# A change to a kernel

A Trainium2 kernel in raw Bass. Each change is traced through the code before it is run; then its result is given, and at the end why.

## The inputs

From the reference program:

~~~python
kernel_name = 'mk_flamingo_gated_d1_seqx_r8_ab13e3'
~~~

The reference program's inputs, by name, type and shape:

~~~text
x: float32 [16, 64, 128]
ctx_1024: float32 [16, 64, 128]
g_xattn: float32 [1]
g_ffn: float32 [1]
L0_xattn_Wk: float32 [128, 128]
L0_xattn_Wv: float32 [128, 128]
L0_xattn_bv: float32 [128]
L0_xattn_Wq: float32 [128, 128]
L0_xattn_bq: float32 [128]
L0_xattn_Wo: float32 [128, 128]
L0_xattn_bo: float32 [128]
L0_ffn_gate_w: float32 [8, 128]
L0_ffn_w1: float32 [512, 8, 128]
L0_ffn_b1: float32 [8, 512]
L0_ffn_w2: float32 [128, 8, 512]
L0_ffn_b2: float32 [8, 128]
~~~

## The kernel

This version passes the check below. Parts that the changes do not touch are left out, as marked.

~~~python
from contextlib import ExitStack
import concourse.bass as bass
from concourse import mybir
ALU = mybir.AluOpType
ACT = mybir.ActivationFunctionType
AX_X = mybir.AxisListType.X
F32, F16, BF16 = mybir.dt.float32, mybir.dt.float16, mybir.dt.bfloat16
I32, U32 = mybir.dt.int32, mybir.dt.uint32
P = 128
BATCH, SEQ = 16, 64
TOKENS = BATCH * SEQ
TILES = TOKENS // P
SIZES = [2, 2, 2, 2]
GROUPS = len(SIZES)
STARTS = [sum(SIZES[:g]) for g in range(GROUPS + 1)]
PIECES = [(0, 2), (2, 4), (4, 8)]
PARTS = 4
EXPERTS, TOP_K, FF = 8, 2, 512
BLOCKS = FF // P
SLOTS = TOP_K * TOKENS
SLOT_TILE = P
EDGES = TOKENS // SLOT_TILE
REGION = TOKENS + SLOT_TILE
PAD_ROW = EXPERTS * REGION
N_TILES = (SLOTS - EXPERTS) // SLOT_TILE + EXPERTS
CLOCK_START, CLOCK_ROWS = 6, 8
AHEAD = 8
LOADS = 4
LANES = 32
HID_PS, HIDS, XS = 3, 3, 3
LAG = 2
ROW = P + 2
TARGET, GATE = P, P + 1
NO_TARGET = 4 * SLOTS
EPS = 1e-5
WSCALE = 16.0
SCORE_SCALE = float(P) ** -0.5
(NORM_T, COPY_NORM_T, QUERIES, COPY_QUERIES, SCORES, MAXIMUM, EXPONENT, PROBS_T, COPY_PROBS_T, ATTEND, RESIDUAL, RSTD2,
 CENTRE, CENTRED_T, COPY_CENTRED_T, HIGH, ROUTE, CHOOSE, LOW, RANKS, EXP_LOGITS, TWICE, FILL, SEND) = range(24)
W1_HIGH = 24
VALUES, COPY_VALUES, NUMBERS = range(25, 28)
TIMES = [-1.2, -0.2, 2.2, 3.0, 4.0, 5.8, 5.2, 5.0, 7.2, 6.9, 9.2, 9.0,
         10.7, 10.8, 10.9, 11.7, 11.1, 14.4, 14.9, 15.5, 13.6, 15.7, 15.8, 15.9]
OFFSETS = [0, 2.7, 6.0, 8.7]
PART_TIMES = [[7.2, 14.1, 16.1, 23.1], [-12.0, 2.7], [2.3, 6.7], [6]]
ORDER = sorted([(TIMES[step] + OFFSETS[g], step, g) for step in range(24) for g in range(GROUPS)]
               + [(PART_TIMES[k][i], W1_HIGH + k, i) for k in range(len(PART_TIMES)) for i in range(len(PART_TIMES[k]))])
ORDER = [(step, g) for _, step, g in ORDER]
WQ, WK, WV, WOT, GATEW, BQ, BV, BO, GX, GF, B1 = 0, P, 2 * P, 3 * P, 4 * P, 4 * P + 8, 4 * P + 9, 4 * P + 10, 5 * P + 10, 5 * P + 11, 5 * P + 12
WCOLS = B1 + EXPERTS * BLOCKS
def gated_block(nc, x, ctx_t, wpack, b2, w1, w2, out):
    ctx = ExitStack()
    with ctx:
        def sb(name, shape, dt):
            return ctx.enter_context(nc.sbuf_tensor(name, shape, dt))
        def sem(name):
            return ctx.enter_context(nc.semaphore(name))
        rows_dram = nc.dram_tensor("dispatched", [PAD_ROW + SLOT_TILE, ROW], I32, kind="Internal").ap()
        results_dram = nc.dram_tensor("results", [SLOTS, P], F32, kind="Internal").ap()
        ident = sb("ident", [P, P], F32)
        ident16 = sb("ident16", [P, P], F16)
        before = sb("before", [P, P], BF16)
        ones = sb("ones", [P, P], BF16)
        iota_i = sb("iota_i", [P, EXPERTS], I32)
        region_i = sb("region_i", [P, EXPERTS], I32)
        region = sb("region", [P, EXPERTS], F32)
        target = sb("target", [P, TILES, TOP_K], I32)
        pad_rows = sb("pad_rows", [P, ROW], I32)
        pad_from = sb("pad_from", [1, EXPERTS], I32)
# ... lines 70 to 78 left out
        x_sb = sb("x_sb", [P, TILES, P], F32)
        ctx_sb = sb("ctx_sb", [P, TOKENS], F32)
        wp = sb("wp", [P, WCOLS], F32)
# ... lines 82 to 84 left out
        w1_hi = sb("w1_hi", [P, EXPERTS, FF], F16)
        w1_lo = sb("w1_lo", [P, EXPERTS, FF], F16)
        b2_16 = sb("b2_16", [P, P], F16)
        fused = sb("fused", [P, 3 * P + 1], F32)
        tanhs = sb("tanhs", [P, 2], F32)
        gelu_first = sb("gelu_first", [P, 2], F32)
        out_bias = sb("out_bias", [P, P], F32)
        x_bias = sb("x_bias", [P, TILES, P], F32)
        stats = sb("stats", [P, TILES, 6], F32)
        meanvar = sb("meanvar", [P, TILES, 2], F32)
        var_eps = sb("var_eps", [P, TILES], F32)
# ... lines 96 to 104 left out
        rden = sb("rden", [P, TILES], F32)
        neg_x1 = sb("neg_x1", [P, TILES, P], F32)
        stats2 = sb("stats2", [P, TILES, 6], F32)
        meanvar2 = sb("meanvar2", [P, TILES, 2], F32)
        var_eps2 = sb("var_eps2", [P, TILES], F32)
        rstd2 = sb("rstd2", [P, TILES], F32)
        centred = sb("centred", [P, TILES, P], F32)
        centred_t = sb("centred_t", [P, TOKENS], F32)
        logits = sb("logits", [P, TILES, EXPERTS], F32)
        sorted_l = sb("sorted_l", [P, TILES, EXPERTS], F32)
        index = sb("index", [P, TILES, EXPERTS], U32)
        choice = sb("choice", [P, TILES, TOP_K, EXPERTS], F32)
        chosen = sb("chosen", [P, TILES, EXPERTS], BF16)
        shifted = sb("shifted", [P, TILES, EXPERTS], F32)
        exps = sb("exps", [P, TILES, EXPERTS], F32)
        exp_sum = sb("exp_sum", [P, TILES], F32)
        exp_rec = sb("exp_rec", [P, TILES], F32)
        gate_scale = sb("gate_scale", [P, 1], F32)
        place = sb("place", [P, TILES, EXPERTS], F32)
        place_k = sb("place_k", [P, TILES, TOP_K, EXPERTS], F32)
        slot_f = sb("slot_f", [P, TILES, TOP_K], F32)
        slot = sb("slot", [P, TOP_K * TILES], U32)
        rows = sb("rows", [P, TILES, TOP_K, ROW], I32)
        counts = sb("counts", [P, EXPERTS], F32)
        over = sb("over", [P, EXPERTS, EDGES], F32)
# ... lines 130 to 148 left out
        bank = [ctx.enter_context(nc.psum_tensor(f"bank{i}", [P, 512], F32)) for i in range(8)]
        v_bank = [bank[1], bank[5]]
        once = bank[0]
        xnt_bank = bank[4]
        q_bank = bank[7]
        turn = [bank[1], bank[5]]
        probs_bank = [bank[2], bank[6]]
        score = [bank[3], bank[0]]
        LOGIT = max(SIZES) * P
        RANK, COUNT = LOGIT + max(SIZES) * EXPERTS, 0
# ... lines 159 to 162 left out
        POOL_CHUNK = 1
        ld_x, ld_ctx, ld_w = [sem(f"ld_x{i}") for i in range(len(PIECES))], sem("ld_ctx"), sem("ld_w")
        ld_b, ld_w1, ld_w2 = sem("ld_b"), sem("ld_w1"), sem("ld_w2")
        pool_set, ident_ok, probs_zero, consts = sem("pool_set"), sem("ident_ok"), sem("probs_zero"), sem("consts")
        dve_set, ones_ok, pads_set, iotas, eps_added = sem("dve_set"), sem("ones_ok"), sem("pads_set"), sem("iotas"), sem("eps_added")
        zeroed = sem("zeroed")
        fused_ps, fused_ok, tanh_ok = sem("fused_ps"), sem("fused_ok"), sem("tanh_ok")
        bias_ok, xbias_ok = sem("bias_ok"), sem("xbias_ok")
        dve = sem("dve")
        var_ok, rstd_ok, xn_ok = sem("var_ok"), sem("rstd_ok"), sem("xn_ok")
        v_ps, v_ok, v_ones = sem("v_ps"), sem("v_ok"), sem("v_ones")
        xnt_ps, xnt_ok, q_ps, q_ok = sem("xnt_ps"), sem("xnt_ok"), sem("q_ps"), sem("q_ok")
        s_ps, sub_ok, prob_ok = sem("s_ps"), sem("sub_ok"), sem("prob_ok")
        pt_ps, pt_ok, o_ps = sem("pt_ps"), sem("pt_ok"), sem("o_ps")
        var2_ok, rstd2_ok, centred_ok = sem("var2_ok"), sem("rstd2_ok"), sem("centred_ok")
        ct_ps, ct_ok, logit_ps = sem("ct_ps"), sem("ct_ok"), sem("logit_ps")
        chosen_ok, rank_ps, shift_ok, exps_ok = sem("chosen_ok"), sem("rank_ps"), sem("shift_ok"), sem("exps_ok")
        hi_ok, lo_ok, twice_ok, row_ok = sem("hi_ok"), sem("lo_ok"), sem("twice_ok"), sem("row_ok")
        group_done = sem("group_done")
        sent, issued = sem("sent"), sem("issued")
        padded, pads_ok, filled = sem("padded"), sem("pads_ok"), sem("filled")
        count_ps, table_ok = sem("count_ps"), sem("table_ok")
# ... lines 185 to 189 left out
        ld_res, out_ok, pool_summed, pool_out_ok, stored = [sem(f"ld_res{i}") for i in range(len(chunks))], sem("out_ok"), sem("pool_summed"), sem("pool_out_ok"), sem("stored")
# ... lines 191 to 193 left out
        HALF = TILES // 2
        def experts_of(i):
            return slice(i * EXPERTS // PARTS, (i + 1) * EXPERTS // PARTS)
        def group(g):
            return slice(STARTS[g], STARTS[g + 1])
        def tiles_of(g):
            return range(STARTS[g], STARTS[g + 1])
        def tokens(g):
            return slice(STARTS[g] * P, STARTS[g + 1] * P)
        def table_values(engine, table, largest, t):
            return nc.values_load_multi_w_load_instructions(
                table[0:1, t:min(t + LOADS, N_TILES)], engines=[engine.engine], min_val=0, max_val=largest,
                skip_runtime_bounds_check_because="VectorE clamps the table to these bounds")[1]
# ... lines 207 to 214 left out
        def _(sp):
# ... lines 216 to 239 left out
            for i, q in enumerate(chunks):
                if i == POOL_CHUNK:
                    sp.wait_ge(pool_out_ok, 1)
                else:
                    sp.wait_ge(out_ok, i + 1 - (i > POOL_CHUNK))
                sp.dma_start(out_view[:, q, :], out_sb[:, q, :]).then_inc(stored, 16)
            sp.wait_ge(stored, 16 * len(chunks))
        def send(pool, g):
            pool.wait_ge(row_ok, g + 1)
            pool.wait_ge(twice_ok, g + 1)
            for t in tiles_of(g):
                for k in range(TOP_K):
                    j = TOP_K * t + k
                    pool.indirect_dma_start(rows_dram, bass.IndirectOffsetOnAxis(ap=slot[:, j:j + 1], axis=0),
                                            rows[:, t, k, :], None).then_inc(sent, 16)
        @block.gpsimd
        def _(pool):
            pool.memset(ident[:], 0.0).then_inc(pool_set, 1)
            pool.memset(minus_half[:], -0.5).then_inc(pool_set, 1)
            pool.wait_ge(pool_set, 2)
# ... lines 260 to 280 left out
            def root(to, with_eps, variance, power):
                nonlocal sums
                sums += 1
                pool.tensor_scalar(with_eps, variance, EPS, None, ALU.add).then_inc(eps_added, 1)
                pool.wait_ge(eps_added, sums)
                return pool.tensor_tensor(to, with_eps, power, ALU.pow)
            for i, (a, b) in enumerate(PIECES):
                h = slice(a, b)
                pool.wait_ge(var_ok, i + 1)
                root(rstd[:, h], var_eps[:, h], meanvar[:, h, 1], minus_half[:, h]).then_inc(rstd_ok, 1)
            pool.wait_ge(bias_ok, 1)
            pool.tensor_tensor(x_bias[:], out_bias[:, None, :].to_broadcast((P, TILES, P)), x_sb[:], ALU.subtract).then_inc(xbias_ok, 1)
            pool.wait_ge(pool_set, 9)
            pool.engine_nop().then_inc(consts, 1)
            pool.memset(pad_rows[:], 0).then_inc(pool_set, 1)
            pool.wait_ge(pool_set, 10)
            pool.memset(pad_rows[:, TARGET:TARGET + 1], NO_TARGET).then_inc(pads_set, 1)
            def rstd_of(g):
                pool.wait_ge(var2_ok, g + 1)
                root(rstd2[:, group(g)], var_eps2[:, group(g)], meanvar2[:, group(g), 1], minus_half[:, group(g)]).then_inc(rstd2_ok, 1)
            for step, g in ORDER:
                if step == RSTD2:
                    rstd_of(g)
                elif step == SEND:
                    send(pool, g)
            pool.engine_nop().then_inc(issued, 1)
            limit = pool.to_reg(SLOTS - 1)
            for t in range(N_TILES):
# ... lines 309 to 318 left out
        def _(act):
# ... lines 320 to 324 left out
            act.activation(fused[:, 0:P], once[:, 0:P], ACT.Copy)
            act.wait_ge(tanh_ok, 1)
            act.activation(fused[:, P:2 * P], once[:, P:2 * P], ACT.Copy, scale=tanhs[:, 0:1])
            act.activation(fused[:, 2 * P:3 * P + 1], once[:, 2 * P:3 * P + 1], ACT.Copy).then_inc(fused_ok, 1)
            def copy_values(h):
                act.wait_ge(v_ps, h + 1)
                act.activation(v_sb[:, h * HALF:(h + 1) * HALF, 0:P], v_bank[h][:, :].rearrange("p (t d) -> p t d", d=P),
                               ACT.Copy).then_inc(v_ok, 1)
            def copy_nt(g):
                act.wait_ge(xnt_ps, g + 1)
                act.activation(xn_t[:, tokens(g)], xnt_bank[:, 0:SIZES[g] * P], ACT.Copy).then_inc(xnt_ok, 1)
            def copy_q(g):
                act.wait_ge(q_ps, g + 1)
                act.activation(q_t[:, tokens(g)], q_bank[:, 0:SIZES[g] * P], ACT.Identity,
                               bias=fused[:, 2 * P:2 * P + 1]).then_inc(q_ok, 1)
# ... lines 340 to 347 left out
            def copy_pt(g):
                act.wait_ge(pt_ps, g + 1)
                act.activation(p_t[:, tokens(g)], probs_bank[g % 2][:, 0:SIZES[g] * P], ACT.Copy).then_inc(pt_ok, 1)
            def centre(g):
                act.wait_ge(var2_ok, g + 1)
                for t in tiles_of(g):
                    m = act.activation(centred[:, t, :], neg_x1[:, t, :], ACT.Identity, bias=meanvar2[:, t, 0:1], scale=-1.0)
                m.then_inc(centred_ok, 1)
            def copy_ct(g):
                act.wait_ge(ct_ps, g + 1)
                act.activation(centred_t[:, tokens(g)], turn[g % 2][:, 0:SIZES[g] * P], ACT.Copy).then_inc(ct_ok, 1)
            def high_part(g):
                act.wait_ge(rstd2_ok, g + 1)
                for t in tiles_of(g):
                    act.activation(row_parts[:, t, 0, 0:P], centred[:, t, :], ACT.Copy,
                                   scale=rstd2[:, t:t + 1]).then_inc(hi_ok, 1)
            def second_rows(g):
                act.wait_ge(lo_ok, g + 1)
                act.activation(row_parts[:, group(g), 1, 0:2 * P], row_parts[:, group(g), 0, 0:2 * P], ACT.Copy).then_inc(twice_ok, 1)
            def exp_logits(g):
                act.wait_ge(shift_ok, g + 1)
                act.activation(exps[:, group(g), :], shifted[:, group(g), :], ACT.Exp).then_inc(exps_ok, 1)
            def weights_hi(to, at, loaded_all, made, i):
                act.wait_ge(loaded_all, 16)
                q = experts_of(i)
                act.activation(to[:, q], at[:, q], ACT.Copy, scale=WSCALE).then_inc(made, 1)
            for step, g in ORDER:
# ... lines 375 to 383 left out
                    copy_pt(g)
                elif step == CENTRE:
                    centre(g)
                elif step == COPY_CENTRED_T:
                    copy_ct(g)
                elif step == HIGH:
                    high_part(g)
                elif step == EXP_LOGITS:
# ... lines 392 to 415 left out
        def _(pe):
            def keep_clock(to, times):
                for _ in range(times):
                    pe.matmul(to, ones[:], ones[:, None, :].to_broadcast((P, 4, P)), start=True, stop=True)
# ... lines 420 to 424 left out
            pe.matmul(ps[:, 0:P], wp[:, WQ:WQ + P], wp[:, WK:WK + P], start=True, stop=True)
            pe.matmul(ps[:, P:2 * P], wp[:, WV:WV + P], wp[:, WOT:WOT + P], start=True, stop=True)
            pe.matmul(ps[:, 2 * P:2 * P + 1], wp[:, WK:WK + P], wp[:, BQ:BQ + 1], start=True, stop=True)
            pe.matmul(ps[:, 2 * P + 1:3 * P + 1], out_bias[:], wp[:, WOT:WOT + P], start=True, stop=True).then_inc(fused_ps, 1)
            def values(h):
                if h == 0:
                    pe.wait_ge(ld_ctx, 16)
                    pe.wait_ge(fused_ok, 1)
                for j in range(HALF):
                    t = h * HALF + j
                    mm = pe.matmul(v_bank[h][:, j * P:(j + 1) * P], ctx_sb[:, t * P:(t + 1) * P], fused[:, P:2 * P],
                                   start=True, stop=True)
                mm.then_inc(v_ps, 1)
            def norm_t(g):
                pe.wait_ge(xn_ok, STARTS[g + 1])
                if g:
                    pe.wait_ge(xnt_ok, g)
                for j in range(SIZES[g]):
                    mm = pe.transpose(xnt_bank[:, j * P:(j + 1) * P], xn[:, STARTS[g] + j, :], ident[:])
                mm.then_inc(xnt_ps, 1)
# ... lines 445 to 451 left out
                          start=True, stop=True).then_inc(q_ps, 1)
            def scores(g):
                pe.wait_ge(q_ok, g + 1)
                if g >= 2:
                    pe.wait_ge(var2_ok, g - 1)
                for j in range(SIZES[g]):
                    for h in range(2):
                        at = (STARTS[g] + j) * P + h * SEQ
                        mm = pe.matmul(score[g % 2][h * SEQ:(h + 1) * SEQ, j * SEQ:(j + 1) * SEQ],
                                       q_t[:, at:at + SEQ], ctx_sb[:, at:at + SEQ],
                                       start=True, stop=True)
                mm.then_inc(s_ps, 1)
            def probs_t(g):
                pe.wait_ge(prob_ok, 2 * (g + 1))
                if g >= 2:
                    pe.wait_ge(pt_ok, g - 1)
                for j in range(SIZES[g]):
                    mm = pe.transpose(probs_bank[g % 2][:, j * P:(j + 1) * P], probs[:, STARTS[g] + j, :], ident[:])
                mm.then_inc(pt_ps, 1)
            def attend(g):
                pe.wait_ge(pt_ok, g + 1)
                if g == 0:
                    pe.wait_ge(v_ones, 1)
                if g < 2:
                    pe.wait_ge(v_ok, g + 1)
                for j in range(SIZES[g]):
                    mm = pe.matmul(score[g % 2][:, j * (P + 1):(j + 1) * (P + 1)], p_t[:, (STARTS[g] + j) * P:(STARTS[g] + j + 1) * P],
                                   v_sb[:, STARTS[g] + j, :], start=True, stop=True)
                mm.then_inc(o_ps, 1)
            def centred_turn(g):
                pe.wait_ge(centred_ok, g + 1)
                if g >= 2:
                    pe.wait_ge(group_done, g - 1)
                for j in range(SIZES[g]):
                    mm = pe.transpose(turn[g % 2][:, j * P:(j + 1) * P], centred[:, STARTS[g] + j, :], ident[:])
                mm.then_inc(ct_ps, 1)
            def route(g):
                pe.wait_ge(ct_ok, g + 1)
                for j in range(SIZES[g]):
                    at = LOGIT + j * EXPERTS
                    mm = pe.matmul(turn[g % 2][:, at:at + EXPERTS], centred_t[:, (STARTS[g] + j) * P:(STARTS[g] + j + 1) * P],
                                   wp[:, GATEW:GATEW + EXPERTS], start=True, stop=True)
                mm.then_inc(logit_ps, 1)
            def ranks(g):
                pe.wait_ge(chosen_ok, g + 1)
                if g == 0:
                    pe.wait_ge(consts, 1)
                for j in range(SIZES[g]):
                    t = STARTS[g] + j
                    at = RANK + j * EXPERTS
                    mm = pe.matmul(turn[g % 2][:, at:at + EXPERTS], before[:], chosen[:, t, :], start=True, stop=t == 0)
                    for u in range(t):
                        mm = pe.matmul(turn[g % 2][:, at:at + EXPERTS], ones[:], chosen[:, u, :], start=False, stop=u == t - 1)
                mm.then_inc(rank_ps, 1)
            pe.wait_ge(ident_ok, 1)
            for step, g in ORDER:
                if step == VALUES:
# ... lines 509 to 516 left out
                    probs_t(g)
                elif step == ATTEND:
                    attend(g)
                elif step == CENTRED_T:
                    centred_turn(g)
                elif step == ROUTE:
                    route(g)
                elif step == RANKS:
# ... lines 525 to 574 left out
        def _(v):
            done = 0
            def then(instruction):
                nonlocal done
                instruction.then_inc(dve, 1)
                done += 1
                return done
            v.memset(b2_in[:], 0.0).then_inc(zeroed, 1)
            v.memset(ones[:], 1.0).then_inc(ones_ok, 1)
            v.memset(v_sb[:, :, P:P + 1], 1.0).then_inc(v_ones, 1)
            v.wait_ge(ld_w, 16)
            v.tensor_copy(out_bias[:], wp[:, BV:BV + 1].to_broadcast((P, P))).then_inc(dve_set, 1)
            def normalise(i):
                v.wait_ge(rstd_ok, i + 1)
                for t in range(*PIECES[i]):
                    v.tensor_scalar(xn[:, t, :], x_sb[:, t, :], meanvar[:, t, 0:1], rstd[:, t:t + 1],
                                    ALU.subtract, ALU.mult).then_inc(xn_ok, 1)
# ... lines 592 to 603 left out
            n = then(v.tensor_tensor(out_bias[:], fused[:, 2 * P + 1:3 * P + 1], wp[:, BO:BO + P], ALU.add))
            v.wait_ge(dve, n)
            v.wait_ge(tanh_ok, 1)
            then(v.tensor_copy(gate_scale[:], tanhs[:, 1:2]))
            v.tensor_scalar(out_bias[:], out_bias[:], tanhs[:, 0:1], None, ALU.mult).then_inc(bias_ok, 1)
            normalise(len(PIECES) - 1)
            def bias_low():
                v.wait_ge(b2hi_ok, 1)
                low = slice(LANES, 2 * LANES)
                v.scalar_tensor_tensor(b2_16[low, :], b2_in[low, :], WSCALE, b2_16[low, :], ALU.mult, ALU.subtract).then_inc(b2_ok, 1)
            def numbers():
                v.wait_ge(iotas, 6)
                n = then(v.tensor_scalar(lane_at[:], lane_i[:], LANES - 0.5, -float(LANES), ALU.is_gt, ALU.mult))
                then(v.tensor_copy(region[:], region_i[:]))
                then(v.tensor_copy(tile_no[:], tile_i[:]))
                then(v.tensor_copy(edge[:], edge_i[:]))
                then(v.tensor_copy(rows[:, :, :, TARGET], target[:]))
                v.wait_ge(dve, n)
                n = then(v.tensor_tensor(lane[:, 0:1], lane_at[:], lane_i[:], ALU.add))
                v.wait_ge(dve, n)
            def score_max(g):
                s = score[g % 2][:, 0:SIZES[g] * SEQ].rearrange("p (j s) -> p j s", j=SIZES[g])
                v.wait_ge(s_ps, g + 1)
                n = then(v.tensor_reduce(s_max[:, group(g)], s, AX_X, ALU.max))
                v.wait_ge(dve, n)
                v.tensor_tensor(s_sub[:, group(g), :], s, s_max[:, group(g), None].to_broadcast((P, SIZES[g], SEQ)),
                                ALU.subtract).then_inc(sub_ok, 1)
            def residual(g):
                attended = score[g % 2][:, 0:SIZES[g] * (P + 1)].rearrange("p (j c) -> p j c", j=SIZES[g])
                v.wait_ge(o_ps, g + 1)
                n = then(v.reciprocal(rden[:, group(g)], attended[:, :, P]))
                v.wait_ge(dve, n)
                v.wait_ge(xbias_ok, 1)
                for j in range(SIZES[g]):
                    t = STARTS[g] + j
                    n = then(v.scalar_tensor_tensor(neg_x1[:, t, :], attended[:, j, 0:P], rden[:, t:t + 1],
                                                    x_bias[:, t, :], ALU.mult, ALU.add))
                v.wait_ge(dve, n)
                for t in tiles_of(g):
                    n = then(v.bn_stats(stats2[:, t, :], neg_x1[:, t, :]))
                v.wait_ge(dve, n)
                for t in tiles_of(g):
                    m = v.bn_aggr(meanvar2[:, t, :], stats2[:, t, :])
                m.then_inc(var2_ok, 1)
            def choose(g):
                v.wait_ge(logit_ps, g + 1)
                v.wait_ge(rstd2_ok, g + 1)
                n = then(v.tensor_tensor(logits[:, group(g), :], turn[g % 2][:, LOGIT:LOGIT + SIZES[g] * EXPERTS].rearrange(
                    "p (j e) -> p j e", j=SIZES[g]), rstd2[:, group(g), None].to_broadcast((P, SIZES[g], EXPERTS)), ALU.mult))
                v.wait_ge(dve, n)
                for t in tiles_of(g):
                    n = then(v.max(sorted_l[:, t, :], logits[:, t, :]))
                v.wait_ge(dve, n)
                for t in tiles_of(g):
                    n = then(v.max_index(index[:, t, :], sorted_l[:, t, :], logits[:, t, :]))
                v.tensor_tensor(shifted[:, group(g), :], sorted_l[:, group(g), :],
                                sorted_l[:, group(g), 0:1].to_broadcast((P, SIZES[g], EXPERTS)), ALU.subtract).then_inc(shift_ok, 1)
                v.wait_ge(dve, n)
                n = then(v.tensor_tensor(choice[:, group(g), :, :], iota_i[:, None, None, :].to_broadcast((P, SIZES[g], TOP_K, EXPERTS)),
                                         index[:, group(g), 0:TOP_K, None].to_broadcast((P, SIZES[g], TOP_K, EXPERTS)), ALU.is_equal))
                v.wait_ge(dve, n)
                v.tensor_tensor(chosen[:, group(g), :], choice[:, group(g), 0, :], choice[:, group(g), 1, :],
                                ALU.add).then_inc(chosen_ok, 1)
            def low_parts(g):
                for t in tiles_of(g):
# ... lines 669 to 672 left out
            def fill_rows_of(g):
                v.wait_ge(exps_ok, g + 1)
                n = then(v.tensor_reduce(exp_sum[:, group(g)], exps[:, group(g), :], AX_X, ALU.add))
                v.wait_ge(dve, n)
                n = then(v.reciprocal(exp_rec[:, group(g)], exp_sum[:, group(g)]))
                v.wait_ge(dve, n)
                then(v.scalar_tensor_tensor(rows[:].bitcast(F32)[:, group(g), :, GATE], exps[:, group(g), 0:TOP_K], gate_scale[:, 0:1],
                                            exp_rec[:, group(g), None].to_broadcast((P, SIZES[g], TOP_K)), ALU.mult, ALU.mult))
                v.wait_ge(rank_ps, g + 1)
                v.tensor_tensor(place[:, group(g), :], turn[g % 2][:, RANK:RANK + SIZES[g] * EXPERTS].rearrange("p (j e) -> p j e", j=SIZES[g]),
                                region[:, None, :].to_broadcast((P, SIZES[g], EXPERTS)), ALU.add).then_inc(group_done, 1)
                v.wait_ge(group_done, g + 1)
                n = then(v.tensor_tensor(place_k[:, group(g), :, :], choice[:, group(g), :, :],
                                         place[:, group(g), None, :].to_broadcast((P, SIZES[g], TOP_K, EXPERTS)), ALU.mult))
                v.wait_ge(dve, n)
                n = then(v.tensor_reduce(slot_f[:, group(g), :], place_k[:, group(g), :, :], AX_X, ALU.add))
                v.wait_ge(dve, n)
                v.tensor_copy(slot[:, TOP_K * STARTS[g]:TOP_K * STARTS[g + 1]],
                              slot_f[:, group(g), :].rearrange("p t k -> p (t k)")).then_inc(row_ok, 1)
            def weights_lo(to, at, hi, hi_made, made_lo, i):
                q = experts_of(i)
                v.wait_ge(hi_made, i + 1)
                v.scalar_tensor_tensor(to[:, q, :], at[:, q, :], WSCALE, hi[:, q, :], ALU.mult, ALU.subtract).then_inc(made_lo, 1)
            for step, g in ORDER:
# ... lines 697 to 699 left out
                    score_max(g)
                elif step == RESIDUAL:
                    residual(g)
                elif step == CHOOSE:
                    choose(g)
                elif step == LOW:
                    low_parts(g)
                elif step == FILL:
                    fill_rows_of(g)
            v.wait_ge(count_ps, 1)
            n = then(v.tensor_copy(counts[:], xnt_bank[:, COUNT:COUNT + EXPERTS]))
            v.wait_ge(dve, n)
            v.tensor_tensor(pad_from[:], counts[0:1, :], region[0:1, :], ALU.add).then_inc(pads_ok, 1)
            n = then(v.tensor_tensor(over[:], counts[:, :, None].to_broadcast((P, EXPERTS, EDGES)), edge[:], ALU.is_gt))
            v.wait_ge(dve, n)
            n = then(v.tensor_reduce(n_tiles[:], over[:], AX_X, ALU.add))
            v.wait_ge(dve, n)
# ... lines 717 to 763 left out
def kernel(**inputs):
# ... lines 765 to 783 left out
    args = [nc.dram_tensor(name, value.shape, mybir.dt.from_np(value.dtype), kind="ExternalInput").ap()
            for name, value in arrays.items()]
    out = nc.dram_tensor("out", (TOKENS, P), F32, kind="ExternalOutput").ap()
# ... lines 787 to 790 left out
~~~

## The check

Each version is built for the chip and then run in the instruction-level simulator with its race detector on. The run must end, and the outputs must be finite and agree with the reference within bounds. A version can fail by a data race, a semaphore race, a deadlock, NaN or inf, wrong values, a read of memory that it has not written, or a refusal by the build. The simulator fills memory that was never written with NaN and refuses most reads of bytes that still belong to an earlier tile.

## Change 1, to the kernel above

~~~diff
--- before.py
+++ after.py
@@ -35,17 +35,42 @@
 EPS = 1e-5
 WSCALE = 16.0
 SCORE_SCALE = float(P) ** -0.5
-(NORM_T, COPY_NORM_T, QUERIES, COPY_QUERIES, SCORES, MAXIMUM, EXPONENT, PROBS_T, COPY_PROBS_T, ATTEND, RESIDUAL, RSTD2,
- CENTRE, CENTRED_T, COPY_CENTRED_T, HIGH, ROUTE, CHOOSE, LOW, RANKS, EXP_LOGITS, TWICE, FILL, SEND) = range(24)
-W1_HIGH = 24
-VALUES, COPY_VALUES, NUMBERS = range(25, 28)
-TIMES = [-1.2, -0.2, 2.2, 3.0, 4.0, 5.8, 5.2, 5.0, 7.2, 6.9, 9.2, 9.0,
-         10.7, 10.8, 10.9, 11.7, 11.1, 14.4, 14.9, 15.5, 13.6, 15.7, 15.8, 15.9]
-OFFSETS = [0, 2.7, 6.0, 8.7]
-PART_TIMES = [[7.2, 14.1, 16.1, 23.1], [-12.0, 2.7], [2.3, 6.7], [6]]
-ORDER = sorted([(TIMES[step] + OFFSETS[g], step, g) for step in range(24) for g in range(GROUPS)]
-               + [(PART_TIMES[k][i], W1_HIGH + k, i) for k in range(len(PART_TIMES)) for i in range(len(PART_TIMES[k]))])
-ORDER = [(step, g) for _, step, g in ORDER]
+(NORM_T, COPY_NORM_T, QUERIES, COPY_QUERIES, SCORES, MAXIMUM, EXPONENT, PROBS_T, COPY_PROBS_T, ATTEND,
+ RESIDUAL, X1_T, COPY_X1_T, STATS, RSTD2, CENTRE, ROUTE, CHOOSE, EXP_LOGITS, RANKS, HIGH, LOW, FILL, TWICE,
+ SEND_FIRST, SEND_SECOND, VALUES, COPY_VALUES, W1_HIGH, NUMBERS) = range(30)
+TIMES = {
+    ATTEND: [14.4, 21.9, 28.8, 31.1],
+    CENTRE: [17.4, 25.7, 31.5, 35.6],
+    CHOOSE: [20.1, 26.6, 32.8, 36.4],
+    COPY_NORM_T: [8.2, 10.0, 19.5, 22.4],
+    COPY_PROBS_T: [13.9, 20.5, 28.3, 30.6],
+    COPY_QUERIES: [9.4, 14.4, 21.9, 23.8],
+    COPY_VALUES: [13.3, 20.9],
+    COPY_X1_T: [17.0, 25.3, 31.2, 34.5],
+    EXPONENT: [11.7, 18.8, 26.4, 29.3],
+    EXP_LOGITS: [21.5, 27.9, 34.1, 37.8],
+    FILL: [22.0, 28.5, 35.4, 38.8],
+    HIGH: [18.1, 27.1, 33.3, 36.8],
+    LOW: [18.9, 27.9, 34.1, 37.7],
+    MAXIMUM: [11.0, 16.9, 24.6, 25.3],
+    NORM_T: [7.5, 9.3, 15.6, 21.0],
+    NUMBERS: [11.6],
+    PROBS_T: [13.2, 19.9, 27.2, 30.1],
+    QUERIES: [8.7, 13.7, 20.4, 23.0],
+    RANKS: [21.6, 27.9, 34.1, 37.8],
+    RESIDUAL: [15.3, 23.0, 29.7, 32.0],
+    ROUTE: [19.3, 25.8, 31.8, 35.0],
+    RSTD2: [17.0, 25.7, 32.2, 35.7],
+    SCORES: [10.0, 15.1, 22.6, 24.8],
+    SEND_FIRST: [23.2, 29.6, 36.7, 41.8],
+    SEND_SECOND: [26.7, 33.2, 39.2, 44.3],
+    STATS: [16.1, 23.9, 30.5, 34.7],
+    TWICE: [19.8, 28.7, 34.9, 38.4],
+    VALUES: [10.5, 16.6],
+    W1_HIGH: [14.9, 16.0, 22.8, 24.3],
+    X1_T: [16.2, 24.0, 30.6, 32.9],
+}
+ORDER = [(step, g) for _, step, g in sorted((TIMES[step][g], step, g) for step in TIMES for g in range(len(TIMES[step])))]
 WQ, WK, WV, WOT, GATEW, BQ, BV, BO, GX, GF, B1 = 0, P, 2 * P, 3 * P, 4 * P, 4 * P + 8, 4 * P + 9, 4 * P + 10, 5 * P + 10, 5 * P + 11, 5 * P + 12
 WCOLS = B1 + EXPERTS * BLOCKS
 def gated_block(nc, x, ctx_t, wpack, b2, w1, w2, out):
@@ -63,7 +88,8 @@
         ones = sb("ones", [P, P], BF16)
         iota_i = sb("iota_i", [P, EXPERTS], I32)
         region_i = sb("region_i", [P, EXPERTS], I32)
-        region = sb("region", [P, EXPERTS], F32)
+        region = sb("region", [1, EXPERTS], F32)
+        region_row = sb("region_row", [P, max(SIZES), EXPERTS], BF16)
         target = sb("target", [P, TILES, TOP_K], I32)
         pad_rows = sb("pad_rows", [P, ROW], I32)
         pad_from = sb("pad_from", [1, EXPERTS], I32)
@@ -85,11 +111,11 @@
         w1_hi = sb("w1_hi", [P, EXPERTS, FF], F16)
         w1_lo = sb("w1_lo", [P, EXPERTS, FF], F16)
         b2_16 = sb("b2_16", [P, P], F16)
-        fused = sb("fused", [P, 3 * P + 1], F32)
+        fused = sb("fused", [P, 3 * P + 1 + EXPERTS], F32)
+        mean_out = sb("mean_out", [P, P], F32)
         tanhs = sb("tanhs", [P, 2], F32)
         gelu_first = sb("gelu_first", [P, 2], F32)
         out_bias = sb("out_bias", [P, P], F32)
-        x_bias = sb("x_bias", [P, TILES, P], F32)
         stats = sb("stats", [P, TILES, 6], F32)
         meanvar = sb("meanvar", [P, TILES, 2], F32)
         var_eps = sb("var_eps", [P, TILES], F32)
@@ -109,8 +135,7 @@
         var_eps2 = sb("var_eps2", [P, TILES], F32)
         rstd2 = sb("rstd2", [P, TILES], F32)
         centred = sb("centred", [P, TILES, P], F32)
-        centred_t = sb("centred_t", [P, TOKENS], F32)
-        logits = sb("logits", [P, TILES, EXPERTS], F32)
+        x1_t = sb("x1_t", [P, TOKENS], F32)
         sorted_l = sb("sorted_l", [P, TILES, EXPERTS], F32)
         index = sb("index", [P, TILES, EXPERTS], U32)
         choice = sb("choice", [P, TILES, TOP_K, EXPERTS], F32)
@@ -119,11 +144,8 @@
         exps = sb("exps", [P, TILES, EXPERTS], F32)
         exp_sum = sb("exp_sum", [P, TILES], F32)
         exp_rec = sb("exp_rec", [P, TILES], F32)
-        gate_scale = sb("gate_scale", [P, 1], F32)
-        place = sb("place", [P, TILES, EXPERTS], F32)
         place_k = sb("place_k", [P, TILES, TOP_K, EXPERTS], F32)
-        slot_f = sb("slot_f", [P, TILES, TOP_K], F32)
-        slot = sb("slot", [P, TOP_K * TILES], U32)
+        slot = sb("slot", [P, TILES, TOP_K], U32)
         rows = sb("rows", [P, TILES, TOP_K, ROW], I32)
         counts = sb("counts", [P, EXPERTS], F32)
         over = sb("over", [P, EXPERTS, EDGES], F32)
@@ -167,7 +189,7 @@
         dve_set, ones_ok, pads_set, iotas, eps_added = sem("dve_set"), sem("ones_ok"), sem("pads_set"), sem("iotas"), sem("eps_added")
         zeroed = sem("zeroed")
         fused_ps, fused_ok, tanh_ok = sem("fused_ps"), sem("fused_ok"), sem("tanh_ok")
-        bias_ok, xbias_ok = sem("bias_ok"), sem("xbias_ok")
+        bias_ok, mean_set, region_set = sem("bias_ok"), sem("mean_set"), sem("region_set")
         dve = sem("dve")
         var_ok, rstd_ok, xn_ok = sem("var_ok"), sem("rstd_ok"), sem("xn_ok")
         v_ps, v_ok, v_ones = sem("v_ps"), sem("v_ok"), sem("v_ones")
@@ -175,10 +197,10 @@
         s_ps, sub_ok, prob_ok = sem("s_ps"), sem("sub_ok"), sem("prob_ok")
         pt_ps, pt_ok, o_ps = sem("pt_ps"), sem("pt_ok"), sem("o_ps")
         var2_ok, rstd2_ok, centred_ok = sem("var2_ok"), sem("rstd2_ok"), sem("centred_ok")
-        ct_ps, ct_ok, logit_ps = sem("ct_ps"), sem("ct_ok"), sem("logit_ps")
+        x1_ok, x1t_ps, x1t_ok, logit_ps = sem("x1_ok"), sem("x1t_ps"), sem("x1t_ok"), sem("logit_ps")
         chosen_ok, rank_ps, shift_ok, exps_ok = sem("chosen_ok"), sem("rank_ps"), sem("shift_ok"), sem("exps_ok")
         hi_ok, lo_ok, twice_ok, row_ok = sem("hi_ok"), sem("lo_ok"), sem("twice_ok"), sem("row_ok")
-        group_done = sem("group_done")
+        placed = sem("placed")
         sent, issued = sem("sent"), sem("issued")
         padded, pads_ok, filled = sem("padded"), sem("pads_ok"), sem("filled")
         count_ps, table_ok = sem("count_ps"), sem("table_ok")
@@ -244,14 +266,15 @@
                     sp.wait_ge(out_ok, i + 1 - (i > POOL_CHUNK))
                 sp.dma_start(out_view[:, q, :], out_sb[:, q, :]).then_inc(stored, 16)
             sp.wait_ge(stored, 16 * len(chunks))
-        def send(pool, g):
+        def send(pool, g, k):
             pool.wait_ge(row_ok, g + 1)
-            pool.wait_ge(twice_ok, g + 1)
+            if k == 0:
+                pool.wait_ge(lo_ok, g + 1)
+            else:
+                pool.wait_ge(twice_ok, g + 1)
             for t in tiles_of(g):
-                for k in range(TOP_K):
-                    j = TOP_K * t + k
-                    pool.indirect_dma_start(rows_dram, bass.IndirectOffsetOnAxis(ap=slot[:, j:j + 1], axis=0),
-                                            rows[:, t, k, :], None).then_inc(sent, 16)
+                pool.indirect_dma_start(rows_dram, bass.IndirectOffsetOnAxis(ap=slot[:, t, k:k + 1], axis=0),
+                                        rows[:, t, k, :], None).then_inc(sent, 16)
         @block.gpsimd
         def _(pool):
             pool.memset(ident[:], 0.0).then_inc(pool_set, 1)
@@ -288,8 +311,6 @@
                 h = slice(a, b)
                 pool.wait_ge(var_ok, i + 1)
                 root(rstd[:, h], var_eps[:, h], meanvar[:, h, 1], minus_half[:, h]).then_inc(rstd_ok, 1)
-            pool.wait_ge(bias_ok, 1)
-            pool.tensor_tensor(x_bias[:], out_bias[:, None, :].to_broadcast((P, TILES, P)), x_sb[:], ALU.subtract).then_inc(xbias_ok, 1)
             pool.wait_ge(pool_set, 9)
             pool.engine_nop().then_inc(consts, 1)
             pool.memset(pad_rows[:], 0).then_inc(pool_set, 1)
@@ -301,8 +322,10 @@
             for step, g in ORDER:
                 if step == RSTD2:
                     rstd_of(g)
-                elif step == SEND:
-                    send(pool, g)
+                elif step == SEND_FIRST:
+                    send(pool, g, 0)
+                elif step == SEND_SECOND:
+                    send(pool, g, 1)
             pool.engine_nop().then_inc(issued, 1)
             limit = pool.to_reg(SLOTS - 1)
             for t in range(N_TILES):
@@ -325,7 +348,7 @@
             act.activation(fused[:, 0:P], once[:, 0:P], ACT.Copy)
             act.wait_ge(tanh_ok, 1)
             act.activation(fused[:, P:2 * P], once[:, P:2 * P], ACT.Copy, scale=tanhs[:, 0:1])
-            act.activation(fused[:, 2 * P:3 * P + 1], once[:, 2 * P:3 * P + 1], ACT.Copy).then_inc(fused_ok, 1)
+            act.activation(fused[:, 2 * P:], once[:, 2 * P:3 * P + 1 + EXPERTS], ACT.Copy).then_inc(fused_ok, 1)
             def copy_values(h):
                 act.wait_ge(v_ps, h + 1)
                 act.activation(v_sb[:, h * HALF:(h + 1) * HALF, 0:P], v_bank[h][:, :].rearrange("p (t d) -> p t d", d=P),
@@ -353,9 +376,9 @@
                 for t in tiles_of(g):
                     m = act.activation(centred[:, t, :], neg_x1[:, t, :], ACT.Identity, bias=meanvar2[:, t, 0:1], scale=-1.0)
                 m.then_inc(centred_ok, 1)
-            def copy_ct(g):
-                act.wait_ge(ct_ps, g + 1)
-                act.activation(centred_t[:, tokens(g)], turn[g % 2][:, 0:SIZES[g] * P], ACT.Copy).then_inc(ct_ok, 1)
+            def copy_x1t(g):
+                act.wait_ge(x1t_ps, g + 1)
+                act.activation(x1_t[:, tokens(g)], turn[g % 2][:, 0:SIZES[g] * P], ACT.Copy).then_inc(x1t_ok, 1)
             def high_part(g):
                 act.wait_ge(rstd2_ok, g + 1)
                 for t in tiles_of(g):
@@ -366,7 +389,10 @@
                 act.activation(row_parts[:, group(g), 1, 0:2 * P], row_parts[:, group(g), 0, 0:2 * P], ACT.Copy).then_inc(twice_ok, 1)
             def exp_logits(g):
                 act.wait_ge(shift_ok, g + 1)
-                act.activation(exps[:, group(g), :], shifted[:, group(g), :], ACT.Exp).then_inc(exps_ok, 1)
+                act.wait_ge(rstd2_ok, g + 1)
+                for t in tiles_of(g):
+                    m = act.activation(exps[:, t, :], shifted[:, t, :], ACT.Exp, scale=rstd2[:, t:t + 1])
+                m.then_inc(exps_ok, 1)
             def weights_hi(to, at, loaded_all, made, i):
                 act.wait_ge(loaded_all, 16)
                 q = experts_of(i)
@@ -384,8 +410,8 @@
                     copy_pt(g)
                 elif step == CENTRE:
                     centre(g)
-                elif step == COPY_CENTRED_T:
-                    copy_ct(g)
+                elif step == COPY_X1_T:
+                    copy_x1t(g)
                 elif step == HIGH:
                     high_part(g)
                 elif step == EXP_LOGITS:
@@ -425,16 +451,20 @@
             pe.matmul(ps[:, 0:P], wp[:, WQ:WQ + P], wp[:, WK:WK + P], start=True, stop=True)
             pe.matmul(ps[:, P:2 * P], wp[:, WV:WV + P], wp[:, WOT:WOT + P], start=True, stop=True)
             pe.matmul(ps[:, 2 * P:2 * P + 1], wp[:, WK:WK + P], wp[:, BQ:BQ + 1], start=True, stop=True)
-            pe.matmul(ps[:, 2 * P + 1:3 * P + 1], out_bias[:], wp[:, WOT:WOT + P], start=True, stop=True).then_inc(fused_ps, 1)
+            pe.matmul(ps[:, 2 * P + 1:3 * P + 1], out_bias[:], wp[:, WOT:WOT + P], start=True, stop=True)
+            pe.wait_ge(mean_set, 1)
+            pe.matmul(ps[:, 3 * P + 1:3 * P + 1 + EXPERTS], mean_out[:], wp[:, GATEW:GATEW + EXPERTS], start=True, stop=True).then_inc(fused_ps, 1)
             def values(h):
                 if h == 0:
                     pe.wait_ge(ld_ctx, 16)
                     pe.wait_ge(fused_ok, 1)
                 for j in range(HALF):
                     t = h * HALF + j
-                    mm = pe.matmul(v_bank[h][:, j * P:(j + 1) * P], ctx_sb[:, t * P:(t + 1) * P], fused[:, P:2 * P],
-                                   start=True, stop=True)
-                mm.then_inc(v_ps, 1)
+                    pe.matmul(v_bank[h][:, j * P:(j + 1) * P], ctx_sb[:, t * P:(t + 1) * P], fused[:, P:2 * P],
+                              start=True, stop=False)
+                if h == 0:
+                    pe.wait_ge(bias_ok, 1)
+                pe.matmul(v_bank[h][:, :], ident[:], out_bias[:, None, :].to_broadcast((P, HALF, P)), start=False, stop=True).then_inc(v_ps, 1)
             def norm_t(g):
                 pe.wait_ge(xn_ok, STARTS[g + 1])
                 if g:
@@ -478,30 +508,36 @@
                     mm = pe.matmul(score[g % 2][:, j * (P + 1):(j + 1) * (P + 1)], p_t[:, (STARTS[g] + j) * P:(STARTS[g] + j + 1) * P],
                                    v_sb[:, STARTS[g] + j, :], start=True, stop=True)
                 mm.then_inc(o_ps, 1)
-            def centred_turn(g):
-                pe.wait_ge(centred_ok, g + 1)
+            def x1_turn(g):
+                pe.wait_ge(x1_ok, STARTS[g + 1])
                 if g >= 2:
-                    pe.wait_ge(group_done, g - 1)
+                    pe.wait_ge(placed, g - 1)
                 for j in range(SIZES[g]):
-                    mm = pe.transpose(turn[g % 2][:, j * P:(j + 1) * P], centred[:, STARTS[g] + j, :], ident[:])
-                mm.then_inc(ct_ps, 1)
+                    mm = pe.transpose(turn[g % 2][:, j * P:(j + 1) * P], neg_x1[:, STARTS[g] + j, :], ident[:])
+                mm.then_inc(x1t_ps, 1)
             def route(g):
-                pe.wait_ge(ct_ok, g + 1)
+                pe.wait_ge(x1t_ok, g + 1)
                 for j in range(SIZES[g]):
                     at = LOGIT + j * EXPERTS
-                    mm = pe.matmul(turn[g % 2][:, at:at + EXPERTS], centred_t[:, (STARTS[g] + j) * P:(STARTS[g] + j + 1) * P],
-                                   wp[:, GATEW:GATEW + EXPERTS], start=True, stop=True)
+                    mm = pe.matmul(turn[g % 2][:, at:at + EXPERTS], x1_t[:, (STARTS[g] + j) * P:(STARTS[g] + j + 1) * P],
+                                   fused[:, 3 * P + 1:], start=True, stop=True)
                 mm.then_inc(logit_ps, 1)
             def ranks(g):
                 pe.wait_ge(chosen_ok, g + 1)
                 if g == 0:
                     pe.wait_ge(consts, 1)
-                for j in range(SIZES[g]):
-                    t = STARTS[g] + j
-                    at = RANK + j * EXPERTS
-                    mm = pe.matmul(turn[g % 2][:, at:at + EXPERTS], before[:], chosen[:, t, :], start=True, stop=t == 0)
-                    for u in range(t):
-                        mm = pe.matmul(turn[g % 2][:, at:at + EXPERTS], ones[:], chosen[:, u, :], start=False, stop=u == t - 1)
+                    pe.wait_ge(region_set, 1)
+                n = SIZES[g]
+                def into(j):
+                    return turn[g % 2][:, RANK + j * EXPERTS:RANK + n * EXPERTS]
+                def counted(u, j):
+                    return chosen[:, u, None, :].to_broadcast((P, n - j, EXPERTS))
+                pe.matmul(into(0), before[:], chosen[:, group(g), :], start=True, stop=False)
+                mm = pe.matmul(into(0), ones[:], region_row[:, 0:n, :], start=False, stop=n == 1 and g == 0)
+                for u in range(STARTS[g]):
+                    mm = pe.matmul(into(0), ones[:], counted(u, 0), start=False, stop=n == 1 and u == STARTS[g] - 1)
+                for j in range(1, n):
+                    mm = pe.matmul(into(j), ones[:], counted(STARTS[g] + j - 1, j), start=False, stop=j == n - 1)
                 mm.then_inc(rank_ps, 1)
             pe.wait_ge(ident_ok, 1)
             for step, g in ORDER:
@@ -517,8 +553,8 @@
                     probs_t(g)
                 elif step == ATTEND:
                     attend(g)
-                elif step == CENTRED_T:
-                    centred_turn(g)
+                elif step == X1_T:
+                    x1_turn(g)
                 elif step == ROUTE:
                     route(g)
                 elif step == RANKS:
@@ -581,7 +617,10 @@
                 return done
             v.memset(b2_in[:], 0.0).then_inc(zeroed, 1)
             v.memset(ones[:], 1.0).then_inc(ones_ok, 1)
+            then(v.memset(region_row[:], 0.0))
             v.memset(v_sb[:, :, P:P + 1], 1.0).then_inc(v_ones, 1)
+            v.wait_ge(ident_ok, 1)
+            v.tensor_scalar(mean_out[:], ident[:], -1.0, 1.0 / P, ALU.mult, ALU.add).then_inc(mean_set, 1)
             v.wait_ge(ld_w, 16)
             v.tensor_copy(out_bias[:], wp[:, BV:BV + 1].to_broadcast((P, P))).then_inc(dve_set, 1)
             def normalise(i):
@@ -604,7 +643,6 @@
             n = then(v.tensor_tensor(out_bias[:], fused[:, 2 * P + 1:3 * P + 1], wp[:, BO:BO + P], ALU.add))
             v.wait_ge(dve, n)
             v.wait_ge(tanh_ok, 1)
-            then(v.tensor_copy(gate_scale[:], tanhs[:, 1:2]))
             v.tensor_scalar(out_bias[:], out_bias[:], tanhs[:, 0:1], None, ALU.mult).then_inc(bias_ok, 1)
             normalise(len(PIECES) - 1)
             def bias_low():
@@ -614,7 +652,9 @@
             def numbers():
                 v.wait_ge(iotas, 6)
                 n = then(v.tensor_scalar(lane_at[:], lane_i[:], LANES - 0.5, -float(LANES), ALU.is_gt, ALU.mult))
-                then(v.tensor_copy(region[:], region_i[:]))
+                then(v.tensor_copy(region[:], region_i[0:1, :]))
+                v.wait_ge(dve, 1)
+                v.tensor_copy(region_row[0:1, :, :], region_i[0:1, None, :].to_broadcast((1, max(SIZES), EXPERTS))).then_inc(region_set, 1)
                 then(v.tensor_copy(tile_no[:], tile_i[:]))
                 then(v.tensor_copy(edge[:], edge_i[:]))
                 then(v.tensor_copy(rows[:, :, :, TARGET], target[:]))
@@ -633,12 +673,12 @@
                 v.wait_ge(o_ps, g + 1)
                 n = then(v.reciprocal(rden[:, group(g)], attended[:, :, P]))
                 v.wait_ge(dve, n)
-                v.wait_ge(xbias_ok, 1)
                 for j in range(SIZES[g]):
                     t = STARTS[g] + j
-                    n = then(v.scalar_tensor_tensor(neg_x1[:, t, :], attended[:, j, 0:P], rden[:, t:t + 1],
-                                                    x_bias[:, t, :], ALU.mult, ALU.add))
-                v.wait_ge(dve, n)
+                    v.scalar_tensor_tensor(neg_x1[:, t, :], attended[:, j, 0:P], rden[:, t:t + 1],
+                                           x_sb[:, t, :], ALU.mult, ALU.subtract).then_inc(x1_ok, 1)
+            def statistics(g):
+                v.wait_ge(x1_ok, STARTS[g + 1])
                 for t in tiles_of(g):
                     n = then(v.bn_stats(stats2[:, t, :], neg_x1[:, t, :]))
                 v.wait_ge(dve, n)
@@ -646,21 +686,20 @@
                     m = v.bn_aggr(meanvar2[:, t, :], stats2[:, t, :])
                 m.then_inc(var2_ok, 1)
             def choose(g):
+                def logits(t):
+                    at = LOGIT + (t - STARTS[g]) * EXPERTS
+                    return turn[g % 2][:, at:at + EXPERTS]
                 v.wait_ge(logit_ps, g + 1)
-                v.wait_ge(rstd2_ok, g + 1)
-                n = then(v.tensor_tensor(logits[:, group(g), :], turn[g % 2][:, LOGIT:LOGIT + SIZES[g] * EXPERTS].rearrange(
-                    "p (j e) -> p j e", j=SIZES[g]), rstd2[:, group(g), None].to_broadcast((P, SIZES[g], EXPERTS)), ALU.mult))
-                v.wait_ge(dve, n)
                 for t in tiles_of(g):
-                    n = then(v.max(sorted_l[:, t, :], logits[:, t, :]))
+                    n = then(v.max(sorted_l[:, t, :], logits(t)))
                 v.wait_ge(dve, n)
                 for t in tiles_of(g):
-                    n = then(v.max_index(index[:, t, :], sorted_l[:, t, :], logits[:, t, :]))
+                    n = then(v.max_index(index[:, t, :], sorted_l[:, t, :], logits(t)))
+                v.wait_ge(dve, n)
+                n = then(v.tensor_tensor(choice[:, group(g), :, :], iota_i[:, None, None, :].to_broadcast((P, SIZES[g], TOP_K, EXPERTS)),
+                                         index[:, group(g), 0:TOP_K, None].to_broadcast((P, SIZES[g], TOP_K, EXPERTS)), ALU.is_equal))
                 v.tensor_tensor(shifted[:, group(g), :], sorted_l[:, group(g), :],
                                 sorted_l[:, group(g), 0:1].to_broadcast((P, SIZES[g], EXPERTS)), ALU.subtract).then_inc(shift_ok, 1)
-                v.wait_ge(dve, n)
-                n = then(v.tensor_tensor(choice[:, group(g), :, :], iota_i[:, None, None, :].to_broadcast((P, SIZES[g], TOP_K, EXPERTS)),
-                                         index[:, group(g), 0:TOP_K, None].to_broadcast((P, SIZES[g], TOP_K, EXPERTS)), ALU.is_equal))
                 v.wait_ge(dve, n)
                 v.tensor_tensor(chosen[:, group(g), :], choice[:, group(g), 0, :], choice[:, group(g), 1, :],
                                 ALU.add).then_inc(chosen_ok, 1)
@@ -676,19 +715,15 @@
                 v.wait_ge(dve, n)
                 n = then(v.reciprocal(exp_rec[:, group(g)], exp_sum[:, group(g)]))
                 v.wait_ge(dve, n)
-                then(v.scalar_tensor_tensor(rows[:].bitcast(F32)[:, group(g), :, GATE], exps[:, group(g), 0:TOP_K], gate_scale[:, 0:1],
+                then(v.scalar_tensor_tensor(rows[:].bitcast(F32)[:, group(g), :, GATE], exps[:, group(g), 0:TOP_K], tanhs[:, 1:2],
                                             exp_rec[:, group(g), None].to_broadcast((P, SIZES[g], TOP_K)), ALU.mult, ALU.mult))
                 v.wait_ge(rank_ps, g + 1)
-                v.tensor_tensor(place[:, group(g), :], turn[g % 2][:, RANK:RANK + SIZES[g] * EXPERTS].rearrange("p (j e) -> p j e", j=SIZES[g]),
-                                region[:, None, :].to_broadcast((P, SIZES[g], EXPERTS)), ALU.add).then_inc(group_done, 1)
-                v.wait_ge(group_done, g + 1)
-                n = then(v.tensor_tensor(place_k[:, group(g), :, :], choice[:, group(g), :, :],
-                                         place[:, group(g), None, :].to_broadcast((P, SIZES[g], TOP_K, EXPERTS)), ALU.mult))
-                v.wait_ge(dve, n)
-                n = then(v.tensor_reduce(slot_f[:, group(g), :], place_k[:, group(g), :, :], AX_X, ALU.add))
-                v.wait_ge(dve, n)
-                v.tensor_copy(slot[:, TOP_K * STARTS[g]:TOP_K * STARTS[g + 1]],
-                              slot_f[:, group(g), :].rearrange("p t k -> p (t k)")).then_inc(row_ok, 1)
+                ranked = turn[g % 2][:, RANK:RANK + SIZES[g] * EXPERTS].rearrange("p (j e) -> p j e", j=SIZES[g])
+                v.tensor_tensor(place_k[:, group(g), :, :], choice[:, group(g), :, :],
+                                ranked[:, :, None, :].to_broadcast((P, SIZES[g], TOP_K, EXPERTS)), ALU.mult).then_inc(placed, 1)
+                v.wait_ge(placed, g + 1)
+                with nc.allow_low_precision(reason="a sum of one row number below 2 ** 24 and zeros, taken in FP32 and stored as an integer"):
+                    v.tensor_reduce(slot[:, group(g), :], place_k[:, group(g), :, :], AX_X, ALU.add).then_inc(row_ok, 1)
             def weights_lo(to, at, hi, hi_made, made_lo, i):
                 q = experts_of(i)
                 v.wait_ge(hi_made, i + 1)
@@ -700,6 +735,8 @@
                     score_max(g)
                 elif step == RESIDUAL:
                     residual(g)
+                elif step == STATS:
+                    statistics(g)
                 elif step == CHOOSE:
                     choose(g)
                 elif step == LOW:
@@ -709,7 +746,7 @@
             v.wait_ge(count_ps, 1)
             n = then(v.tensor_copy(counts[:], xnt_bank[:, COUNT:COUNT + EXPERTS]))
             v.wait_ge(dve, n)
-            v.tensor_tensor(pad_from[:], counts[0:1, :], region[0:1, :], ALU.add).then_inc(pads_ok, 1)
+            v.tensor_tensor(pad_from[:], counts[0:1, :], region[:], ALU.add).then_inc(pads_ok, 1)
             n = then(v.tensor_tensor(over[:], counts[:, :, None].to_broadcast((P, EXPERTS, EDGES)), edge[:], ALU.is_gt))
             v.wait_ge(dve, n)
             n = then(v.tensor_reduce(n_tiles[:], over[:], AX_X, ALU.add))
~~~

### Trace

1. Hunks in order.
 - The step list becomes 30 names, with a dictionary `TIMES`.
 - `region` shrinks to `[1, EXPERTS]`. `region_row` (BF16, `[P, 2, 8]`), `mean_out` and `x1_t` are new.
 - `fused` grows to 393 columns. `x_bias`, `logits`, `gate_scale`, `place` and `slot_f` go. `slot` becomes `[P, TILES, TOP_K]`.
 - Semaphores: `mean_set`, `region_set`, `x1_ok`, `x1t_ps`, `x1t_ok` and `placed` replace `xbias_ok`, `ct_*` and `group_done`.
 - `send` is split by k. GpSimd loses the `x_bias` block.
 - ScalarE: a wider `fused` copy, `copy_x1t`, and `exp_logits` per tile with `scale=rstd2`.
 - PE: a `mean_out` matmul into `once`, a bias matmul in `values` on banks 1 and 5, `x1_turn`, `route` on `fused`, and `ranks` regrouped.
 - VectorE: the `region_row` and `mean_out` set-up, `statistics` split off `residual`, `choose` reading PSUM directly, and a shorter `fill_rows_of`.

2. Does the new order deadlock? Producers against consumers:
 - SCORES(2) 22.6 needs `var2_ok` 1 from STATS(0) 16.1; SCORES(3) 24.8 needs STATS(1) 23.9.
 - X1_T(2) 30.6 needs `placed` 1 from FILL(0) 22.0; X1_T(3) 32.9 needs FILL(1) 28.5.
 - HIGH(3) 36.8 follows RSTD2(3) 35.7; TWICE(3) 38.4 follows LOW(3) 37.7, then FILL(3) 38.8.
 - ATTEND(1) 21.9 follows COPY_VALUES(1) 20.9.
 Each visible wait looks back in the common time order, so these form no cycle.

3. Does `pe.wait_ge(bias_ok, 1)` in VALUES(0) stall the engine that feeds it? VectorE makes `bias_ok` before `normalise(len(PIECES) - 1)`, from `fused_ok` and `tanh_ok`. ScalarE makes `fused_ok` from `fused_ps`, which precedes the PE's step loop. NORM_T(0) and NORM_T(1) need `xn_ok` 2 and 4, pieces 0 and 1; NORM_T(1) also needs `xnt_ok` 1. No cycle appears in the printed lines; lines 592 to 603 are left out.

4. Who writes `mean_out` before the PE reads it? `v.wait_ge(ident_ok, 1)`, then `tensor_scalar(mean_out, ident, -1.0, 1.0 / P, ...)` with `mean_set`; the PE has `pe.wait_ge(mean_set, 1)`. Output columns are 385 to 392 of bank 0, within 512. Its `start=True` clears bits over the bank but leaves data, and the earlier four matmuls there are complete single groups. The values are -(I - 1/P)·GATEW, and `neg_x1` times this is the centred x1 times GATEW, so the sign agrees.

5. The `values` matmuls, run by hand for h=0 on bank 1:
 - j=0: `start=True, stop=False` writes columns 0 to 127 and sets their bits.
 - j=1: `start=True` again, columns 128 to 255.
 - j=2: columns 256 to 383.
 - j=3: columns 384 to 511, `start=True`.
 Then `pe.matmul(v_bank[h][:, :], ident[:], out_bias[:, None, :]..., start=False, stop=True)` covers all 512 columns. Which bits are set at that moment? By the Trainium skill's PSUM page, a first matmul of a group clears the written bits of the whole 2 KiB bank on the quadrants that it writes, not just of its own columns. All four outputs cover 128 partitions, hence all four quadrants. So j=1 clears the bits of 0 to 127, j=2 those of 128 to 255, and j=3 those of 256 to 383. Only 384 to 511 remain set.

6. On a chip the closing matmul therefore adds on columns 384 to 511 and overwrites columns 0 to 383 with plain `out_bias`. Products j=0, 1 and 2 are lost. For h=1 on bank 5 the loop is the same: tiles 4, 5 and 6 lose theirs and tile 7 keeps it. `copy_values` then puts `out_bias` alone into `v_sb` for six of eight tiles. On a chip the memory is written and finite, and PE order makes this the same on every schedule. No later line restores the products.

7. Does it reach the output? `attend(0)` uses `v_sb` of tiles 0 and 1, so attended/den equals `out_bias` with no context term. `neg_x1 = that - x_sb` then feeds the residual, routing and experts. The difference is the tanh-gated attention output. It vanishes only where the first gate's tanh is zero; the gate's drawn value is not printed.

8. Is the bias algebra otherwise sound? Each probability row divided by its own sum has weight one, so adding `out_bias` to each V row gives the old bias after `rden`. The ones column P lies outside the copy's `0:P`. The intent holds only where accumulation happens, that is on tiles 3 and 7.

9. Does `ranks` have the same fault? `into(0)` gets one `start=True` over all 16 columns with `chosen[:, group(g), :]`; everything later is `start=False`. For g=0: before·chosen, then `region_row`, then j=1 adds chosen 0 on columns 8 to 15. For g=3: u=0 to 5 are added to both tiles, then chosen 6 to tile 7. The count of earlier tiles is right. Logit bits are cleared too, but nothing accumulates there afterwards.

10. Is `region_row` exact in BF16? Printed sizes give REGION 1152 = 9·128; assuming entry e is e·REGION, the largest is 8064 = 63·128, which fits eight significant bits. The memset is the first printed `then` on VectorE, `v.wait_ge(dve, 1)` orders it before the row 0 write, and `region_set` guards the PE.

11. Bank sharing on `turn`: x1 transposes write, ScalarE copies after `x1t_ps`, `route` waits `x1t_ok`, VectorE reads after `logit_ps`, `ranks` waits `chosen_ok`, and the multiply waits `rank_ps`. X1_T(g+2) waits `placed`. X1_T(0) on bank 1 comes after ATTEND(0), which waited `v_ok` 1; bank 5 likewise through `v_ok` 2. These accesses are ordered.

12. Removed waits: `choose` no longer waits for `rstd2_ok`, and it reads no `rstd2`. `exp_logits` has gained that wait. A positive rstd preserves the ranking, and scaling the shifted logits in Exp gives the old value. `low_parts` is partly left out, so nothing is claimed about its own waits.

13. `send` with k=0 waits `lo_ok` and `row_ok`; k=1 waits `twice_ok`. `row_ok` comes from the reduce behind the GATE write in VectorE's strict FIFO, with a completed `placed` wait between. The transfer total stays 16. Operands: the max and multiply take one PSUM tensor each, which is legal, and `slot` has its low-precision allowance.

14. The riskiest remaining accesses close through the semaphores above. The fault found is in steps 5 and 6: on a chip, repeated bank-wide clearing makes the bias matmul overwrite six of eight value tiles. The run should end with finite numbers that disagree with the reference. The residual doubts are a zero gate in the inputs and the left-out lines.

Verdict before the run: it gives wrong values (chance of passing: 8 in 100).

### Result

The version failed with a data race.

~~~text
RaceCondition: Single-core race (core 0)
READ(ctx_sb) without proper synchronization with prior op WRITE(ctx_sb) that updates ld_ctx to 16, but this READ only waited on ld_ctx >= 0. The prior op is SDMA packets on HWDGE queue of SP (qSPDynamicHW) engines 0,1,2,3,4,5,6,7,8,9,10,11,12,13,14,15 (#3 on engine 0).
Prior Instruction I-55 :  SP DMACopy out=[dt.float32@ctx_sb_set:[[1024, 128], [1, 1024]]] in=[dt.float32@in_ctx_t_set:[[1024, 128], [1, 1024]]] queue=qSPDynamicHW mode=Copy oob_is_err=True cce_op=AluOpType.bypass single_packet=False ant_dge_precooked=True  update:S[ld_ctx]+=16
Current Instruction I-1419 :  PE Matmult wait:S[q_ok]>=1 out=[dt.float32@bank3_set:[[512, 64], [1, 64]]] in=[dt.float32@ctx_sb_set:[[1024, 128], [1, 64]], dt.float32@q_t_set:[[1024, 128], [1, 64]]] start_tensor_calc=True stop_tensor_calc=True tile_size=(128, 64) tile_position=(0, 0) 
~~~

## Trying a fix

The PE's scores matmul I-1419 waits only `q_ok` >= 1 and reads `ctx_sb`; the load I-55 raises `ld_ctx` to 16, of which the PE has waited for nothing. Its printed `ld_ctx` wait sits in `values(0)`. VALUES(0) stood at -12.0, ahead of SCORES(0) at 4.0; the new `TIMES` gives 10.5 against 10.0. `scores(0)` must wait itself, which keeps the order. The same slip hits `centred`: HIGH once followed COPY_CENTRED_T, whose `ct_ps` wait covered `centred_ok`; `copy_x1t` covers nothing of it, so `high_part` needs that wait. Steps 5 and 6 hold too, for a chip: each `start=True` in `values` clears the bank's bits, so the bias matmul overwrites three tiles of four. One bias matmul with `start=True` over all 512 columns, then four accumulating products, cures this.

~~~diff
--- before.py
+++ after.py
@@ -381,4 +381,5 @@
                 act.activation(x1_t[:, tokens(g)], turn[g % 2][:, 0:SIZES[g] * P], ACT.Copy).then_inc(x1t_ok, 1)
             def high_part(g):
+                act.wait_ge(centred_ok, g + 1)
                 act.wait_ge(rstd2_ok, g + 1)
                 for t in tiles_of(g):
@@ -459,11 +460,11 @@
                     pe.wait_ge(ld_ctx, 16)
                     pe.wait_ge(fused_ok, 1)
+                    pe.wait_ge(bias_ok, 1)
+                pe.matmul(v_bank[h][:, :], ident[:], out_bias[:, None, :].to_broadcast((P, HALF, P)), start=True, stop=False)
                 for j in range(HALF):
                     t = h * HALF + j
-                    pe.matmul(v_bank[h][:, j * P:(j + 1) * P], ctx_sb[:, t * P:(t + 1) * P], fused[:, P:2 * P],
-                              start=True, stop=False)
-                if h == 0:
-                    pe.wait_ge(bias_ok, 1)
-                pe.matmul(v_bank[h][:, :], ident[:], out_bias[:, None, :].to_broadcast((P, HALF, P)), start=False, stop=True).then_inc(v_ps, 1)
+                    mm = pe.matmul(v_bank[h][:, j * P:(j + 1) * P], ctx_sb[:, t * P:(t + 1) * P], fused[:, P:2 * P],
+                                   start=False, stop=j == HALF - 1)
+                mm.then_inc(v_ps, 1)
             def norm_t(g):
                 pe.wait_ge(xn_ok, STARTS[g + 1])
@@ -482,4 +483,6 @@
                           start=True, stop=True).then_inc(q_ps, 1)
             def scores(g):
+                if g == 0:
+                    pe.wait_ge(ld_ctx, 16)
                 pe.wait_ge(q_ok, g + 1)
                 if g >= 2:
~~~

The load reaches 16 without the PE, so the new `ld_ctx` wait cannot block, and every CENTRE(g) precedes HIGH(g) on ScalarE. The bias matmul sets all 512 columns' bits before the products, which then add; `bias_ok` was already waited for in `values(0)`. What remains is another ordering that the old list gave silently, perhaps in a left-out line, or an objection to the regrouped `ranks`. These weigh moderately. Chance of passing: 75 in 100.

The patched version passed the check.

The run confirms that the three hunks together pass the check; none was tested alone, so neither the `centred_ok` wait nor the regrouped `values` is proven, and the patched version was not run on a chip. The patch cures the fault and keeps the change. It gives up one overlap: the products of `values(0)` now wait for `bias_ok`. The `ld_ctx` wait could also stand before the PE's step loop. That the load needs nothing of the PE rests on left-out SP lines.

## Why change 1 failed

On its own engine, a wait covers only what is issued after it. In the passing kernel the one in `values(0)` came first on the PE's queue and so protected every later read of `ctx_sb`. The deciding rule is the race message's, and the Trainium skill's DMA page agrees: only the full completion count says that the data has landed. A chip would be exposed too. If the load were late, the scores would use stale bytes; how often that happens is not run.

The trace in hindsight. Step 2 answers only its own question, whether the new order deadlocks. It compared times only for waits already in the code, and neither it nor a later step asked which wait had covered `ctx_sb` in `scores`. "SCORES: [10.0" beside "VALUES: [10.5" and the lone `if h == 0` wait showed the race. Step 14's claim that the remaining accesses close through the semaphores is false, and so is its forecast, repeated in the verdict, that the run ends with finite wrong values: the run stopped at the data race.

Step 12 missed another lost wait, the one for `centred` in `high_part`. The patched version restores it; no run showed that fault by itself.

Steps 5 and 6 name a likely second fault, resting on the PSUM page's bank-wide clearing. The patched version mends it as well, but no run showed it: the failing run stopped at the race in `scores(0)`, which comes earlier in the PE's order.

To carry over. When a change reorders steps on an engine, list for each step every buffer it reads or writes and find what orders that access after the earlier ones it depends on. A wait placed in the step that used to come first no longer protects an access moved ahead of it.
